# Transformer stack: gated attention, routed experts, small-head attention, routed experts

A Trainium2 kernel in raw Bass, and a series of changes to it. Each change is traced through the code, then its result is given.

The kernel keeps the residual `x` for 1024 tokens in SBUF as eight 128-token tiles and adds to it in four stages: gated attention, an expert layer, a small-head attention and a second expert layer. Each engine has its own instruction stream. The tensor engine turns normalised tiles and multiplies into eight PSUM banks, while the scalar and vector engines read those banks. The gpsimd engine takes powers and products and gathers rows, and the sync engine issues the stores and most of the plain loads. Everything between engines is ordered by counting semaphores such as `xn_ready`, `xnT_ready`, `x_added` and `sd_add`, and the same PSUM banks are reused by successive stages.

## The inputs

The reference program's inputs, by name, type and shape:

~~~text
L0_attn_a_x: float32 [2, 512, 256]
L0_attn_a_w_qkv: float32 [5120, 256]
L0_attn_a_w_o: float32 [256, 2048]
L0_attn_a_q_norm_w: float32 [128]
L0_attn_a_q_norm_b: float32 [128]
L0_attn_a_k_norm_w: float32 [128]
L0_attn_a_k_norm_b: float32 [128]
L0_attn_b_Wq: bfloat16 [256, 256]
L0_attn_b_bq: bfloat16 [256]
L0_attn_b_Wk: bfloat16 [256, 64]
L0_attn_b_bk: bfloat16 [64]
L0_attn_b_Wv: bfloat16 [256, 64]
L0_attn_b_bv: bfloat16 [64]
L0_attn_b_Wo: bfloat16 [256, 256]
L0_ffn_router_w: float32 [64, 256]
L0_ffn_router_bias: float32 [64]
L0_ffn_gate_w: float32 [64, 64, 256]
L0_ffn_up_w: float32 [64, 64, 256]
L0_ffn_down_w: float32 [64, 256, 64]
L0_ffn_sh_gate_w: float32 [2, 256, 256]
L0_ffn_sh_up_w: float32 [2, 256, 256]
L0_ffn_sh_down_w: float32 [2, 256, 256]
~~~

## The kernel

This version passes the check below. Parts that the changes do not touch are left out, as marked.

~~~python
from contextlib import ExitStack
import numpy as np
import concourse.bass as bass
from concourse import mybir
F32 = mybir.dt.float32
BF16 = mybir.dt.bfloat16
U32 = mybir.dt.uint32
ACT = mybir.ActivationFunctionType
ALU = mybir.AluOpType
AX = mybir.AxisListType.X
ds = bass.ds
P = 128
B, S, D = 2, 512, 256
N = B * S
NT = N // P
ST = S // P
KT = D // P
LN_EPS, HEAD_EPS = 1e-5, 1e-6
H, KV, HD = 16, 4, 128
REP = H // KV
QC, KC = REP * HD, HD
COLS = QC + 2 * KC
LAG = REP + 1
BH, BKV, BD = 16, 4, 16
BCOLS = (BH + 2 * BKV) * BD
SPLITS = 8
E, TOPK, F, CAP, SF = 64, 4, 64, 32, 512
SLOTS = E * CAP
EG = P // CAP
GROUPS = E // EG
LOW = 16300
ROUTE = 46
FT = SF // P
FAR = 4096.0
SCORE_AT = [2 * S - P, 2 * S, S, 0]
TURNED_AT = [0, S, 2 * S, 2 * S - P]
WIDE = 2 * S + 2 * P
IN_BANK = [[3], [2, 0], [1]]
NB = len(IN_BANK)
def program(nc, t, out):
    with ExitStack() as ctx:
        def sb(name, shape, dt=F32, stack=ctx):
            return stack.enter_context(nc.sbuf_tensor(name, shape, dt))
        def sem(name):
            return ctx.enter_context(nc.semaphore(name))
        ps = ctx.enter_context(nc.psum_tensor("ps", [P, 8, 512], F32))
        wide = ps[:, 4:7, :].rearrange("p a b -> p (a b)")
        x = sb("x_res", [P, NT, D])
        xn = sb("xn", [P, NT, D])
        xnT = sb("xnT", [P, KT, N])
        ident = sb("ident", [P, P])
        identb = sb("identb", [P, P], BF16)
# ... lines 53 to 135 left out
        QW, KW = BH * BD, BKV * BD
        PAIR = 2 * (QW + KW)
# ... lines 138 to 161 left out
        xn_dram = nc.dram_tensor("xn_rows", [N, D], F32).ap()
        y_dram = nc.dram_tensor("y_rows", [SLOTS, D], F32).ap()
# ... lines 164 to 266 left out
        TILES, HEADS = 2 * KV * ST, 2 * KV * REP
        LAST = HEADS + LAG + 1
        def steps(eng, body):
            first = LAG + 2
            for s in range(first):
                body(s, s)
            with eng.Fori(0, KV - 1) as i:
                for c in range(8):
                    body(i * 8 + (first + c), first + c, i)
            for s in range(first + 8 * (KV - 1), LAST):
                body(s, s)
# ... lines 278 to 285 left out
        TURN_AT = (0, 4, 4, 4)
        TURN_BANKS = ((2, 3, 7), (6, 0, 1))
        MARKED_BY = (0, 0, 0, 1, 2, 4, 6, 8)
        OUT_BANK = (0, 1, 3)
        def first_bank(r):
            return 4 if r < LAG and r % 2 == 1 else 0
        def bank_set(u):
            first = 4 * (u % 2)
            return ps[:, first:first + NB, :].rearrange("p a b -> p (a b)")
        def key_head(r, i):
            return r // 4 if i is None else i + r // 4
        def group_of(r, i):
            return r // 8 if i is None else i + r // 8
        block = ctx.enter_context(nc.Block())
        @block.sync
        def _(sp):
            sp.dma_start(x[:, 0:ST, :], t["x"][0].rearrange("(n p) d -> p n d", p=P)).then_inc(ld_x[0], 16)
            sp.dma_start(x[:, ST:NT, :], t["x"][1].rearrange("(n p) d -> p n d", p=P)).then_inc(ld_x[1], 16)
            sp.dma_start(ident[:], t["ident"]).then_inc(ld_const, 16)
            sp.dma_start(cosf[:], t["cosf"]).then_inc(ld_const, 16)
            sp.dma_start(sinf[:], t["sinf"]).then_inc(ld_const, 16)
            sp.dma_start(nvec[:], t["nvec"]).then_inc(ld_const, 16)
            sp.dma_start(identb[:], t["identb"]).then_inc(ld_const, 16)
            sp.dma_start(maskb[:], t["maskb"]).then_inc(ld_const, 16)
            for g in range(KV):
                if g >= 2:
                    sp.wait_ge(kv_mm, 8 * (g - 1))
                sp.dma_start(wq[:, g % 2], t["w_qkv"][g]).then_inc(ld_wq[g % 2], 16)
                if g >= 2:
                    sp.wait_ge(gate_mm, 8 * (g - 1))
                if g != 1:
                    sp.dma_start(wg[:], t["w_gate"][max(g - 1, 0)]).then_inc(ld_wg, 16)
                if g == 1:
                    sp.dma_start(wo[:], t["w_o"]).then_inc(ld_wo, 16)
            sp.wait_ge(gate_mm, 8 * (KV - 1))
            sp.dma_start(wg[:], t["w_gate"][KV - 1]).then_inc(ld_wg, 16)
            sp.wait_ge(oT_done, HEADS)
            for tile, name in ((wsg, "w_sgate"), (wsu, "w_sup"), (wsd, "w_sdown"), (wr, "w_router"),
                               (rbias, "rbias"), (iota, "iota"), (near, "near"), (number, "number"), (nought, "nought"), (parity, "parity"), (tri, "tri"), (ones, "ones")):
                sp.dma_start(tile[:], t[name]).then_inc(ld_sh, 16)
            sp.dma_start(wgu[:], t["w_gateup"]).then_inc(ld_gu, 16)
            sp.wait_ge(wo_mm, NT)
            sp.dma_start(wd[:], t["w_down"]).then_inc(ld_dn, 16)
            for tile, name in ((bb, "b_bias"), (bcos, "b_cos"), (bsin, "b_sin")):
                sp.dma_start(tile[:], t[name]).then_inc(ld_b, 16)
            def experts(l):
                sp.wait_ge(xn_ready, (2 * l + 2) * NT)
                if l > 0:
                    for g in range(GROUPS):
                        sp.wait_ge(xg_in[g], l * 16)
                sp.dma_start(xn_dram.rearrange("(n p) d -> p n d", p=P), xn[:]).then_inc(xn_out, 16)
                for g in range(GROUPS):
                    sp.wait_ge(yg_done, l * GROUPS + g + 1)
                    sp.dma_start(y_dram[g * P:(g + 1) * P, :], yg[:, g % 2]).then_inc(y_out[g % 2], 16)
            experts(0)
            experts(1)
            sp.wait_ge(x_added, NT * 4)
            sp.dma_start(out.rearrange("b (n p) d -> p (b n) d", p=P), x[:]).then_inc(stored, 16)
            sp.wait_ge(stored, 16)
        @block.gpsimd
        def _(pool):
            pool.memset(half[:], -0.5).then_inc(half_ready, 1)
            pool.wait_ge(half_ready, 1)
            def ln_power(r, b):
                pool.wait_ge(ln_var, 2 * r + b + 1)
                at = slice(b * ST, (b + 1) * ST)
                pool.tensor_tensor(ln_rs[:, at], ln_ve[:, at], half[:, at], ALU.pow).then_inc(ln_rstd, 1)
            for b in range(B):
                ln_power(0, b)
            def step(s, r, i=None):
                if 1 <= r <= TILES:
                    n = (r - 1) % ST
                    pool.wait_ge(norm_done, s * (REP + 1))
                    if r >= 2:
                        pool.wait_ge(rope_done, s - 1)
                    pool.tensor_tensor(ma[:, 0:REP], nq[:, 0:REP], rotA[:, 0, n:n + 1].broadcast_to([P, REP, HD]),
                                       ALU.mult).then_inc(rotA_done, 1)
                    pool.tensor_tensor(ma[:, REP], nq[:, REP], rotA[:, 1, n], ALU.mult).then_inc(rotA_done, 1)
                if r < TILES:
                    pool.wait_ge(st_done, 2 * (s + 1))
                    pool.tensor_tensor(hrs[:], hve[:], half[:, 0:REP + 1], ALU.pow).then_inc(head_pow, 1)
                    pool.wait_ge(head_pow, s + 1)
                    pool.tensor_tensor(hnm[:], hneg[:], hrs[:], ALU.mult).then_inc(head_rs, 1)
            pool.wait_ge(tab_ready, 1)
            steps(pool, step)
            def small_heads():
                pool.memset(bv[:], 0.0).then_inc(bv_zero, 1)
                pool.wait_ge(ld_b, 3 * 16)
                for q in range(NT // 2):
                    pool.wait_ge(b_qkv, q + 1)
                    if q > 0:
                        pool.wait_ge(b_rot, q)
                    for n in range(2):
                        for c, (at, w) in enumerate(((0, QW), (QW, KW))):
                            heads = lambda v: v.rearrange("p (h d) -> p h d", d=BD)
                            tile = (q % 2) * 2 + n
                            pool.tensor_tensor(heads(bt1[:, 2 * at + n * w:2 * at + (n + 1) * w]), heads(bqkv[:, tile, at:at + w]),
                                               bcos[:, tile, c:c + 1].broadcast_to([P, w // BD, BD]), ALU.mult).then_inc(b_cosp, 1)
            def experts(l):
                def hidden(c):
                    pool.wait_ge(sh_act, l * 8 + c + 1)
                    pool.wait_ge(sh_up, l * 8 + c + 1)
                    at = hsh[:, c % FT, (c // FT) * S:(c // FT + 1) * S]
                    pool.tensor_tensor(at, at, hup[:, c], ALU.mult).then_inc(sh_h, 1)
                for b in range(B):
                    ln_power(2 * l + 1, b)
                if l == 0:
                    pool.wait_ge(wo_mm, NT)
                    pool.dma_start(wb[:], t["w_bqkv"]).then_inc(ld_bw, 16)
                    pool.dma_start(wob[:], t["w_bo"]).then_inc(ld_bw, 16)
                for c in range(8):
                    hidden(c)
                pool.wait_ge(tokens_ready, l + 1)
                pool.wait_ge(xn_out, (l + 1) * 16)
                pool.wait_ge(sh_h, (l + 1) * 8)
                for g in range(GROUPS):
                    pool.indirect_dma_start(
                        out=xg[:, g], out_offset=None, in_=xn_dram,
                        in_offset=bass.IndirectOffsetOnAxis(ap=token_of[:, g:g + 1], axis=0),
                        bounds_check=N - 1, oob_is_err=False).then_inc(xg_in[g], 16)
                for i in range(2):
                    pool.wait_ge(y_out[i], (l + 1) * GROUPS // 2 * 16)
                pool.wait_ge(slots_ready, l + 1)
                for n in range(NT):
                    if n >= 2 or l > 0:
                        pool.wait_ge(x_added, 2 * l * NT + NT + n - 1)
                    for j in range(TOPK):
                        pool.indirect_dma_start(
                            out=gath[:, n % 2, j], out_offset=None, in_=y_dram,
                            in_offset=bass.IndirectOffsetOnAxis(ap=slot_of[:, j, n:n + 1], axis=0),
                            bounds_check=SLOTS - 1, oob_is_err=False).then_inc(rows_in[n % 2], 16)
                    if l == 0 and n >= NT - 2:
                        ln_power(2, n - (NT - 2))
            experts(0)
            small_heads()
            experts(1)
        @block.scalar
        def _(act):
            def xnT_copies(r):
                for c in range(NT // 2):
                    act.wait_ge(xn_turned, r * NT + 2 * c + 2)
                    nc.scalar.copy(xnT[:, :, c * 2 * P:(c + 1) * 2 * P].rearrange("p k (n q) -> p n k q", n=2),
                                   ps[:, TURN_AT[r] + c, :].rearrange("p (n k q) -> p n k q", n=2, k=KT)).then_inc(xnT_ready, 1)
            xnT_copies(0)
            for c in range(2):
                act.wait_ge(tab_turned, c + 1)
                nc.scalar.copy(biasT[:, c], ps[:, 4 + c, :]).then_inc(tab_ready, 1)
            def step(s, r, i=None):
                if 1 <= r <= TILES:
                    act.wait_ge(head_rs, s)
                    if r >= 2:
                        act.wait_ge(rope_done, s - 1)
                    bank = first_bank(r - 1)
                    for h in range(REP + 1):
                        src = ps[:, bank, h * HD:(h + 1) * HD] if h < REP else ps[:, bank + 1, 0:HD]
                        nc.scalar.activation(nq[:, h], src, ACT.Identity, bias=hnm[:, h:h + 1],
                                             scale=hrs[:, h:h + 1]).then_inc(norm_done, 1)
                if r >= LAG + 1:
                    act.wait_ge(gate_mm, s - LAG)
                    if r >= LAG + 3:
                        act.wait_ge(oT_done, s - LAG - 2)
                    nc.scalar.activation(gate[:, (r - LAG - 1) % 2], ps[:, 2, :], ACT.Tanh, scale=0.5).then_inc(gate_done, 1)
                if LAG <= r < LAST - 1:
                    kp = (r - LAG) % 2
                    if r >= LAG + 1:
                        act.wait_ge(p_turned, s - LAG)
                    for bank, tiles in enumerate(IN_BANK):
                        act.wait_ge(max_done, (s - LAG) * NB + bank + 1)
                        for i4 in tiles:
                            at = SCORE_AT[i4]
                            op = nc.scalar.activation(probs[:, at:at + (i4 + 1) * P], wide[:, at:at + (i4 + 1) * P],
                                                      ACT.Exp, bias=negmax[:, kp, i4:i4 + 1],
                                                      accum_out=sums[:, kp, i4:i4 + 1])
                        op.then_inc(exp_done, 1)
                if 1 <= r <= TILES:
                    act.wait_ge(kv_mm, s)
                    if r >= LAG + 1:
                        act.wait_ge(pv_mm, s - LAG)
                    nc.scalar.copy(vA[:, ((r - 1) // ST) % 2, (r - 1) % ST],
                                   ps[:, first_bank(r - 1) + 1, KC:2 * KC]).then_inc(v_done, 1)
                if LAG <= r < LAST - 1:
                    act.wait_ge(p_turned, s - LAG + 1)
                    for a, b in ((0, S), (S, 2 * S), (2 * S, WIDE)):
                        nc.scalar.copy(pT[:, a:b], wide[:, a:b]).then_inc(pT_done, 1)
            steps(act, step)
            def small_heads():
                xnT_copies(2)
                act.wait_ge(bv_zero, 1)
                def step(s, r, i=None):
                    if r < BH:
                        if r >= 2:
                            act.wait_ge(b_pturned, s - 1)
                        kp = r % 2
                        banks = bank_set(r)
                        for bank, tiles in enumerate(IN_BANK):
                            act.wait_ge(b_max, s * NB + bank + 1)
                            for i4 in tiles:
                                at = SCORE_AT[i4]
                                op = nc.scalar.activation(bp[:, kp, at:at + (i4 + 1) * P], banks[:, at:at + (i4 + 1) * P],
                                                          ACT.Exp, bias=negmax[:, kp, i4:i4 + 1],
                                                          accum_out=sums[:, kp, i4:i4 + 1])
                            op.then_inc(b_exp, 1)
                    if 1 <= r <= BH:
                        act.wait_ge(b_pturned, s)
                        banks = bank_set(r - 1)
                        for a, z in ((0, S), (S, 2 * S), (2 * S, WIDE)):
                            nc.scalar.copy(bpT[:, (r - 1) % 4, a:z], banks[:, a:z]).then_inc(b_pT, 1)
                    if r >= 5 and (r - 2) % 4 == 3:
                        g = key_head(r - 5, i)
                        act.wait_ge(b_pv, g + (b * BKV + 1))
                        dst = boT[:, g] if i is None else boT[:, ds(g, 1)].rearrange("p a b -> p (a b)")
                        nc.scalar.copy(dst, ps[:, 3, :]).then_inc(b_oT, 1)
                for b in range(B):
# ... lines 499 to 511 left out
                    small_steps(act, b, step)
            def experts(l):
                xnT_copies(2 * l + 1)
                act.wait_ge(shifted, l + 1)
                nc.scalar.activation(ex[:], lg[:], ACT.Exp).then_inc(ex_done, 1)
                for c in range(8):
                    act.wait_ge(sh_mm, (l * 8 + c + 1) * 2 - 1)
                    nc.scalar.activation(hsh[:, c % FT, (c // FT) * S:(c // FT + 1) * S], ps[:, c % 2, :],
                                         ACT.Silu).then_inc(sh_act, 1)
                    act.wait_ge(sh_mm, (l * 8 + c + 1) * 2)
                    if l > 0 and c == 0:
                        act.wait_ge(x_added, (2 * l + 1) * NT)
                    nc.scalar.copy(hup[:, c], ps[:, 2 + c % 2, :]).then_inc(sh_up, 1)
                for it in range(GROUPS + 2):
                    if it < GROUPS:
                        g, u = it, l * GROUPS + it
                        act.wait_ge(xg_turned, u + 1)
                        nc.scalar.copy(xgT[:, g % 2].rearrange("p k s -> p (k s)"),
                                       ps[:, g % 2, 0:KT * P]).then_inc(xgT_done, 1)
                    if 1 <= it <= GROUPS:
                        g, u = it - 1, l * GROUPS + it - 1
                        act.wait_ge(gu_mm, u + 1)
                        if g >= 2:
                            act.wait_ge(hg_done, 2 * u - 2)
                        nc.scalar.activation(gact[:, g % 2], ps[:, 2 + g % 2, 0:F], ACT.Silu).then_inc(gact_done, 1)
                    if it >= 2:
                        g, u = it - 2, l * GROUPS + it - 2
                        act.wait_ge(hg_turned, u + 1)
                        nc.scalar.copy(hgT[:, g % 2], ps[:, 4, 0:P]).then_inc(hgT_done, 1)
            experts(0)
            small_heads()
            experts(1)
        @block.vector
        def _(dve):
            def ln_tile(r, n):
                if r > 0:
                    dve.wait_ge(x_added, (r - 1) * NT + n + 1)
                dve.bn_stats(ln_st[:, n], x[:, n]).then_inc(ln_stats, 1)
            def ln_moments(r, b):
                for n in range(b * ST, (b + 1) * ST):
                    dve.wait_ge(ln_stats, r * NT + n + 1)
                    dve.bn_aggr(ln_mv[:, n], ln_st[:, n]).then_inc(ln_aggr, 1)
                dve.wait_ge(ln_aggr, r * NT + (b + 1) * ST)
                at = slice(b * ST, (b + 1) * ST)
                dve.tensor_scalar(ln_ve[:, at], ln_mv[:, at, 1], LN_EPS, None, ALU.add).then_inc(ln_var, 1)
            def ln_apply(r, b):
                dve.wait_ge(ln_rstd, 2 * r + b + 1)
                for n in range(b * ST, (b + 1) * ST):
                    dve.tensor_scalar(xn[:, n], x[:, n], ln_mv[:, n, 0:1], ln_rs[:, n:n + 1], ALU.subtract,
                                      ALU.mult).then_inc(xn_ready, 1)
            def ln_behind(r, n):
                ln_tile(r, n)
                if n % ST == ST - 1:
                    ln_moments(r, n // ST)
                if n == NT - 2 or n == NT - 1:
                    ln_apply(r, n - (NT - 2))
            for b in range(B):
                dve.wait_ge(ld_x[b], 16)
                for n in range(b * ST, (b + 1) * ST):
                    ln_tile(0, n)
                ln_moments(0, b)
            for b in range(B):
                ln_apply(0, b)
            dve.wait_ge(ld_const, 6 * 16)
            dve.tensor_scalar(nvec[:, 0:2], nvec[:, 0:2], HD ** -0.5, None, ALU.mult).then_inc(tab_step, 1)
# ... lines 577 to 590 left out
                dve.tensor_tensor(halves(ta), halves(cosf[:]), over_tiles(b), ALU.mult).then_inc(tab_step, 1)
                dve.tensor_tensor(halves(tb), halves(sinf[:]), over_tiles(b, True), ALU.mult).then_inc(tab_step, 1)
                done += 4
                dve.wait_ge(tab_step, done)
                dve.tensor_tensor(ta, ta, tb, ALU.add).then_inc(tab_step, 1)
                done += 1
            def add_output(n):
                dve.wait_ge(wo_mm, n + 1)
                dve.tensor_tensor(x[:, n], x[:, n], ps[:, OUT_BANK[n % len(OUT_BANK)], 0:D], ALU.add).then_inc(x_added, 1)
                ln_behind(1, n)
            def step(s, r, i=None):
                J = REP + 1
                def rotated():
                    n = (r - 1) % ST
                    dve.wait_ge(norm_done, s * J)
                    if r >= 2:
                        dve.wait_ge(qk_turned, s - 1)
                    swapped = lambda a: a.rearrange("p h (a b) -> p h a b", a=2)[:, :, ::-1, :]
                    plain = lambda a: a.rearrange("p h (a b) -> p h a b", a=2)
# ... lines 610 to 671 left out
                if r >= LAG + 1:
# ... lines 673 to 678 left out
                    dve.scalar_tensor_tensor(out=dst, in0=gate[:, k % 2], scalar=1.0, in1=ps[:, 7, :], op0=ALU.add,
                                             op1=ALU.mult).then_inc(oT_done, 1)
                if r >= LAST - ST + 1:
                    add_output(r - (LAST - ST + 1))
# ... lines 683 to 691 left out
            def small_heads():
                dve.wait_ge(ld_b, 3 * 16)
                def step(s, r, i=None):
                    if r < BH:
                        banks = bank_set(r)
                        for bank, tiles in enumerate(IN_BANK):
                            dve.wait_ge(b_s, s * NB + bank + 1)
                            for i4 in tiles:
                                at = SCORE_AT[i4]
                                op = dve.tensor_reduce(negmax[:, r % 2, i4:i4 + 1], banks[:, at:at + (i4 + 1) * P], AX,
                                                       ALU.max, negate=True)
                            op.then_inc(b_max, 1)
                    if r < BH:
                        kp = r % 2
                        dve.wait_ge(b_exp, (s + 1) * NB)
                        if r >= 1 or b > 0:
                            dve.wait_ge(b_norm, s * ST)
                        dve.reciprocal(rinv[:], sums[:, kp]).then_inc(b_rinv, 1)
                        dve.wait_ge(b_rinv, s + 1)
                        for i4 in range(ST):
                            at = SCORE_AT[i4]
                            dve.tensor_scalar(bp[:, kp, at:at + (i4 + 1) * P], bp[:, kp, at:at + (i4 + 1) * P],
                                              rinv[:, i4:i4 + 1], None, ALU.mult).then_inc(b_norm, 1)
                    if r % 4 == 3:
                        g = key_head(r, i)
                        dve.wait_ge(b_v, 2 * b + 2)
                        if r > 3 or b > 0:
                            dve.wait_ge(b_pv, g + b * BKV)
                        src = bv[:, :, g] if i is None else bv[:, :, ds(g, 1)].rearrange("p a b c -> p a (b c)")
                        dve.tensor_copy(bvc[:], src).then_inc(b_vc, 1)
                for b in range(B):
                    for q in range(2 * b, 2 * b + 2):
                        dve.wait_ge(b_mm, 2 * q + 2)
                        if q > 1:
                            dve.wait_ge(b_v, q - 1)
                        n = (q % 2) * 2
                        dve.tensor_tensor(bqkv[:, n:n + 2], ps[:, 2 + n:4 + n, 0:BCOLS],
                                          bb[:].unsqueeze(1).broadcast_to([P, 2, BCOLS]), ALU.add).then_inc(b_qkv, 1)
                    for q in range(2 * b, 2 * b + 2):
                        dve.wait_ge(b_qkv, q + 1)
                        if q > 0:
                            dve.wait_ge(b_rot, q)
                        for n in range(2):
                            for c, (at, w) in enumerate(((0, QW), (QW, KW))):
                                heads = lambda v: v.rearrange("p (h u d) -> p h u d", u=2, d=BD // 2)
                                tile = (q % 2) * 2 + n
                                dve.tensor_tensor(heads(bt2[:, 2 * at + n * w:2 * at + (n + 1) * w]),
                                                  heads(bqkv[:, tile, at:at + w])[:, :, ::-1],
                                                  bsin[:, tile, c:c + 1].rearrange("p o (u d) -> p o u d", u=2)
                                                  .broadcast_to([P, w // BD, 2, BD // 2]), ALU.mult).then_inc(b_sinp, 1)
                        dve.wait_ge(b_cosp, 4 * (q + 1))
# ... lines 743 to 764 left out
                            dve.tensor_copy(bqs[:].rearrange("p n h c d -> p (n h) c d")[:, :, 3 * part:3 * part + w],
                                            qv.broadcast_to([P, 2 * BH, w, BD])).then_inc(b_stack, 1)
                            dve.tensor_copy(bks[:].rearrange("p n h c d -> p (n h) c d")[:, :, part::3],
                                            kv.broadcast_to([P, 2 * BKV, w, BD])).then_inc(b_stack, 1)
                    small_steps(dve, b, step)
                    for n in range(ST):
                        dve.wait_ge(b_wo, b * ST + n + 1)
                        at = b * ST + n
                        dve.tensor_tensor(x[:, at], x[:, at], ps[:, n % 2, 0:D], ALU.add).then_inc(x_added, 1)
                        ln_tile(3, at)
                    ln_moments(3, b)
                dve.wait_ge(b_wo, B * ST)
                for b in range(B):
                    ln_apply(3, b)
            def experts(l):
                done = l * ROUTE
                def link(op):
                    nonlocal done
                    done += 1
                    op.then_inc(route, 1)
                def linked():
                    dve.wait_ge(route, done)
                over_e = lambda a: a.unsqueeze(2).broadcast_to([P, NT, E])
# ... lines 788 to 790 left out
                if l == 0:
                    dve.wait_ge(ld_sh, 12 * 16)
                link(dve.tensor_tensor(lb[:], bank, rbias[:].unsqueeze(1).broadcast_to([P, NT, E]), ALU.add))
                linked()
                dve.tensor_tensor(lg[:], bank, over_e(rmax[:]), ALU.subtract).then_inc(shifted, 1)
# ... lines 796 to 802 left out
                linked()
                link(dve.tensor_tensor(hot[:], iota[:].unsqueeze(1).unsqueeze(1).broadcast_to([P, TOPK, NT, E]),
                                       expert[:].unsqueeze(3).broadcast_to([P, TOPK, NT, E]), ALU.is_equal))
                linked()
# ... lines 807 to 821 left out
                for n in range(NT):
                    if n >= 3:
                        dve.wait_ge(mark_used, l * NT + n - 2)
                    dve.tensor_tensor(mark[n % 3], count[:, n].unsqueeze(2).broadcast_to([P, E, CAP]),
                                      near[:].unsqueeze(1).broadcast_to([P, E, CAP]), ALU.is_equal).then_inc(marked, 1)
                dve.wait_ge(mark_used, (l + 1) * NT)
                found = ps[:, 4, 0:2 * GROUPS].rearrange("p (g c) -> p g c", c=2)
# ... lines 829 to 872 left out
                for n in range(NT):
                    dve.wait_ge(sd_mm, l * NT + n + 1)
                    dve.tensor_tensor(x[:, n], x[:, n], ps[:, n % 2, 0:D], ALU.add).then_inc(sd_add, 1)
                    dve.wait_ge(rows_in[n % 2], (l * NT // 2 + n // 2 + 1) * TOPK * 16)
                    dve.wait_ge(sd_add, l * NT + n + 1)
                    for j in range(TOPK):
                        if j > 0:
                            dve.wait_ge(mixed, (l * NT + n) * (TOPK - 1) + j)
                        dve.scalar_tensor_tensor(out=x[:, n], in0=gath[:, n % 2, j], scalar=share[:, j, n:n + 1],
                                                 in1=x[:, n], op0=ALU.mult, op1=ALU.add) \
                            .then_inc(mixed if j < TOPK - 1 else x_added, 1)
                    if l == 0:
                        ln_behind(2, n)
            experts(0)
            small_heads()
            experts(1)
        @block.tensor
        def _(pe):
            def turn_xn(r, b):
                for n in range(b * ST, (b + 1) * ST):
                    pe.wait_ge(xn_ready, r * NT + n + 1)
                    for k in range(KT):
                        at = (n % 2 * KT + k) * P
                        mm = pe.transpose(ps[:, TURN_AT[r] + n // 2, at:at + P], xn[:, n, k * P:(k + 1) * P], ident[:])
                    mm.then_inc(xn_turned, 1)
            pe.wait_ge(ld_const, 6 * 16)
            for b in range(B):
                turn_xn(0, b)
            for c in range(2):
                pe.wait_ge(tab_step, 6 + 5 * c)
                for n in range(ST):
                    mm = pe.transpose(ps[:, 4 + c, n * P:(n + 1) * P], gate[:, 0, n * HD:(n + 1) * HD], ident[:])
                mm.then_inc(tab_turned, 1)
            pe.wait_ge(xnT_ready, NT // 2)
            pe.wait_ge(tab_ready, 2)
            def project(dst, s, r, i, a, b):
                st, n = (r // ST) % 2, r % ST
                col = st * S + n * P
                for k in range(KT):
                    if i is None:
                        w = wq[:, (r // 8) % 2, k, a:b]
                    else:
                        w = wq[:, ds((i + r // 8) % 2, 1), k, a:b].rearrange("p a b -> p (a b)")
                    mm = pe.matmul(dst, xnT[:, k, col:col + P], w, start=(k == 0), stop=(k == KT - 1))
                return mm
            def project_out(n):
                if n == 0:
                    pe.wait_ge(ld_wo, 16)
                    pe.wait_ge(oT_done, HEADS - REP)
                if n == ST:
                    pe.wait_ge(oT_done, HEADS)
                if n >= len(OUT_BANK):
                    pe.wait_ge(x_added, n - len(OUT_BANK) + 1)
                for h in range(H):
                    mm = pe.matmul(ps[:, OUT_BANK[n % len(OUT_BANK)], 0:D], oT[:, h, n // ST, (n % ST) * P:(n % ST + 1) * P],
                                   wo[:, h], start=(h == 0), stop=(h == H - 1))
                mm.then_inc(wo_mm, 1)
            def step(s, r, i=None):
                J = REP + 1
# ... lines 932 to 950 left out
                if r >= LAG + 1:
# ... lines 952 to 955 left out
                    if r >= LAG + 2:
                        pe.wait_ge(oT_done, s - LAG - 1)
                    for j in range(ST):
                        mm = pe.matmul(ps[:, 7, j * P:S], vA[:, st, j], pT[:, TURNED_AT[j]:TURNED_AT[j] + S - j * P],
# ... lines 960 to 991 left out
                if r < LAG:
                    for tile in (0, 1) if r == 0 else (r + 1,) if r + 1 < LAG else ():
                        project_queries(tile, tile)
                        project_keys(tile, tile)
                    if r >= 1:
                        turn_last()
# ... lines 998 to 1004 left out
                if LAG <= r < LAST - 1:
# ... lines 1006 to 1019 left out
                    if r >= LAG + 1:
                        pe.wait_ge(gate_done, s - LAG)
                    for c in range(KT):
                        mm = pe.matmul(ps[:, 2, :], wg[:, c, h * HD:(h + 1) * HD], xnT[:, c, st * S:(st + 1) * S],
                                       start=(c == 0), stop=(c == KT - 1))
                    mm.then_inc(gate_mm, 1)
            steps(pe, step)
            for n in range(ST, NT):
                project_out(n)
            for b in range(B):
                turn_xn(1, b)
            def small_heads():
                def project_small(b):
                    for n in range(ST):
                        m = b * ST + n
                        for k in range(KT):
                            mm = pe.matmul(ps[:, 2 + n, 0:BCOLS], xnT[:, k, m * P:(m + 1) * P], wb[:, k],
                                           start=(k == 0), stop=(k == KT - 1))
                        mm.then_inc(b_mm, 1)
                turn_xn(2, 0)
                pe.wait_ge(xnT_ready, 2 * NT // 2 + ST // 2)
                pe.wait_ge(ld_bw, 2 * 16)
                project_small(0)
                turn_xn(2, 1)
                pe.wait_ge(xnT_ready, 3 * NT // 2)
                def step(s, r, i=None):
                    if r < BH:
                        banks = bank_set(r)
                        for bank, tiles in enumerate(IN_BANK):
                            if r >= 2:
                                pe.wait_ge(b_pT, (s - 2) * 3 + bank + 1)
                            for i4 in tiles:
                                at = SCORE_AT[i4]
                                if i is None:
                                    q, k = bqT[:, r, i4 * P:(i4 + 1) * P], bkT[:, r // 4, 0:(i4 + 1) * P]
                                else:
                                    q = bqT[:, ds(i * 4 + r, 1), i4 * P:(i4 + 1) * P].rearrange("p a b -> p (a b)")
                                    k = bkT[:, ds(i + r // 4, 1), 0:(i4 + 1) * P].rearrange("p a b -> p (a b)")
                                pe.matmul(banks[:, at:at + (i4 + 1) * P], q, k, start=True, stop=False)
                                mm = pe.matmul(banks[:, at + i4 * P:at + (i4 + 1) * P], identb[:], maskb[:], start=False, stop=True)
                            mm.then_inc(b_s, 1)
                    if r >= 5 and (r - 2) % 4 == 3:
                        g = key_head(r - 5, i)
                        pe.wait_ge(b_pT, (s - 1) * 3)
                        pe.wait_ge(b_vc, g + (b * BKV + 1))
                        if r > 5 or b > 0:
                            pe.wait_ge(b_oT, g + b * BKV)
                        for j in range(ST):
                            for h in range(4):
                                at, w = TURNED_AT[j], S - j * P
                                mm = pe.matmul(ps[h * 32:(h + 1) * 32, 3, j * P:S], bvc[:, j], bpT[:, h, at:at + w],
                                               start=(j == 0), stop=(j == ST - 1))
                        mm.then_inc(b_pv, 1)
                    if 1 <= r <= BH:
                        pe.wait_ge(b_norm, s * ST)
                        banks = bank_set(r - 1)
                        for i4 in range(ST):
                            for j in range(i4 + 1):
                                src = SCORE_AT[i4] + j * P
                                at = TURNED_AT[j] + (i4 - j) * P
                                mm = pe.transpose(banks[:, at:at + P], bp[:, (r - 1) % 2, src:src + P], ident[:])
                        mm.then_inc(b_pturned, 1)
                for b in range(B):
                    if b > 0:
                        pe.wait_ge(x_added, 2 * NT + ST * b)
                        project_small(b)
                    for n in range(ST):
                        m = b * ST + n
                        banks = TURN_BANKS[n % 2]
                        pe.wait_ge(b_stack, 6 * (m // 2 + 1))
                        if n >= 2:
                            pe.wait_ge(b_qkT, 3 * (m - 1))
                        for h in range(BH):
                            pe.transpose(ps[:, banks[h // 8], :].bitcast(BF16)[:, (h % 8) * P:(h % 8 + 1) * P],
                                         bqs[:, n % 2, h].rearrange("p a b -> p (a b)"), identb[:])
# ... lines 1095 to 1101 left out
                    for n in range(ST):
                        if n >= 2:
                            pe.wait_ge(x_added, 2 * NT + b * ST + n - 1)
                        for g in range(BKV):
                            mm = pe.matmul(ps[:, n % 2, 0:D], boT[:, g, n * P:(n + 1) * P], wob[:, g],
                                           start=(g == 0), stop=(g == BKV - 1))
                        mm.then_inc(b_wo, 1)
            def experts(l):
                if l > 0:
                    for b in range(B):
                        turn_xn(3, b)
                pe.wait_ge(xnT_ready, (2 * l + 2) * NT // 2)
                if l == 0:
                    pe.wait_ge(ld_sh, 12 * 16)
                for n in range(NT):
                    for k in range(KT):
                        mm = pe.matmul(ps[:, 4, n * E:(n + 1) * E], xnT[:, k, n * P:(n + 1) * P], wr[:, k],
                                       start=(k == 0), stop=(k == KT - 1))
                mm.then_inc(r_mm, 1)
                tile = 0
                for c in range(8):
# ... lines 1123 to 1136 left out
                    while tile < MARKED_BY[c]:
                        pe.wait_ge(marked, l * NT + tile + 1)
                        if tile == 0:
                            pe.matmul(ps[:, 4, 0:2 * GROUPS], identb[:], nought[:], start=True, stop=False)
# ... lines 1141 to 1145 left out
                if l == 0:
                    pe.wait_ge(ld_gu, 16)
                    pe.wait_ge(ld_dn, 16)
                pe.wait_ge(sh_up, (l + 1) * 8)
                pe.wait_ge(tokens_ready, l + 1)
                for it in range(GROUPS + 3):
# ... lines 1152 to 1157 left out
                    if 1 <= it <= GROUPS:
# ... lines 1159 to 1162 left out
                        for k in range(KT):
                            for e in range(EG):
                                mm = pe.matmul(ps[e * CAP:(e + 1) * CAP, 2 + g % 2, 0:2 * F], xgT[:, g % 2, k, e * CAP:(e + 1) * CAP],
                                               wgu[:, k, g * EG + e], start=(k == 0), stop=(k == KT - 1))
                        mm.then_inc(gu_mm, 1)
                    if 2 <= it <= GROUPS + 1:
# ... lines 1169 to 1173 left out
                    if it >= 3:
# ... lines 1175 to 1178 left out
                        for e in range(EG):
                            mm = pe.matmul(ps[e * CAP:(e + 1) * CAP, 6 + g % 2, 0:D], hgT[:, g % 2, e * CAP:(e + 1) * CAP],
                                           wd[:, (g * EG + e) // 2], start=True, stop=True)
                        mm.then_inc(dn_mm, 1)
                pe.wait_ge(sh_h, (l + 1) * 8)
                for n in range(NT):
                    if n >= 2:
                        pe.wait_ge(sd_add, l * NT + n - 1)
                    for f in range(FT):
                        mm = pe.matmul(ps[:, n % 2, 0:D], hsh[:, f, n * P:(n + 1) * P], wsd[:, f],
                                       start=(f == 0), stop=(f == FT - 1))
                    mm.then_inc(sd_mm, 1)
            experts(0)
            small_heads()
            experts(1)
def constants():
    f = np.float32
    inv = f(1) / (f(1e6) ** (np.arange(0, HD, 2, dtype=f) / f(HD)))
    ang = np.outer(np.arange(S, dtype=f), inv).astype(f)
    c, s = np.cos(ang).astype(f), np.sin(ang).astype(f)
    by_tile = lambda a: np.ascontiguousarray(a.reshape(ST, P, -1).transpose(1, 0, 2))
    bf = mybir.dt.np(BF16)
    mask = np.where(np.arange(P)[None, :] > np.arange(P)[:, None], f(-3e38), f(0))
    row = np.arange(P)
# ... lines 1203 to 1206 left out
    return {
        "b_cos": for_both(np.concatenate([bc, bc], 1)),
        "b_sin": for_both(np.concatenate([-bs, bs], 1)),
        "iota": np.tile(np.arange(E, dtype=f), (P, 1)),
        "nought": np.zeros((P, 2 * GROUPS)).astype(bf),
        "near": np.tile(np.arange(CAP, dtype=f) - f(FAR), (P, 1)),
        "number": np.stack([np.tile(np.arange(NT), (P, 1)), np.tile(row[:, None], (1, NT))], 2).astype(f).astype(bf),
        "parity": np.stack([row // CAP % 2 == 0, row // CAP % 2 == 1], 1).astype(f),
        "tri": (row[:, None] < row[None, :]).astype(bf),
        "ones": np.ones((P, P)).astype(bf),
        "ident": np.eye(P, dtype=f),
        "identb": np.eye(P).astype(bf),
# ... lines 1219 to 1254 left out
def kernel(**inputs):
# ... lines 1256 to 1259 left out
    t = {n: nc.dram_tensor(f"in_{n}", a.shape, mybir.dt.from_np(a.dtype), kind="ExternalInput").ap() for n, a in arrays.items()}
    out = nc.dram_tensor("out_x", (B, S, D), F32, kind="ExternalOutput").ap()
# ... lines 1262 to 1265 left out
~~~

## The check

Each version is built for the chip and then run in the instruction-level simulator with its race detector on. The run must end, and the outputs must be finite and agree with the reference within bounds. A version can fail by a data race (a PSUM bank conflict among them), a semaphore race, a deadlock, NaN or inf, wrong values, a read of memory that it has not written, or a refusal by the build. The simulator fills memory that was never written with NaN and refuses most reads of bytes that still belong to an earlier tile.

## Change 1, to the kernel above

This one passes the check and is taken as given; a later change starts from it.

~~~diff
--- before.py
+++ after.py
@@ -37,7 +37,7 @@
 WIDE = 2 * S + 2 * P
 IN_BANK = [[3], [2, 0], [1]]
 NB = len(IN_BANK)
-def program(nc, t, out):
+def program(nc, t, out, upto=4):
     with ExitStack() as ctx:
         def sb(name, shape, dt=F32, stack=ctx):
             return stack.enter_context(nc.sbuf_tensor(name, shape, dt))
@@ -319,15 +319,19 @@
                     sp.dma_start(wo[:], t["w_o"]).then_inc(ld_wo, 16)
             sp.wait_ge(gate_mm, 8 * (KV - 1))
             sp.dma_start(wg[:], t["w_gate"][KV - 1]).then_inc(ld_wg, 16)
-            sp.wait_ge(oT_done, HEADS)
-            for tile, name in ((wsg, "w_sgate"), (wsu, "w_sup"), (wsd, "w_sdown"), (wr, "w_router"),
-                               (rbias, "rbias"), (iota, "iota"), (near, "near"), (number, "number"), (nought, "nought"), (parity, "parity"), (tri, "tri"), (ones, "ones")):
-                sp.dma_start(tile[:], t[name]).then_inc(ld_sh, 16)
-            sp.dma_start(wgu[:], t["w_gateup"]).then_inc(ld_gu, 16)
-            sp.wait_ge(wo_mm, NT)
-            sp.dma_start(wd[:], t["w_down"]).then_inc(ld_dn, 16)
-            for tile, name in ((bb, "b_bias"), (bcos, "b_cos"), (bsin, "b_sin")):
-                sp.dma_start(tile[:], t[name]).then_inc(ld_b, 16)
+            if upto >= 2:
+                sp.wait_ge(oT_done, HEADS)
+                for tile, name in ((wsg, "w_sgate"), (wsu, "w_sup"), (wsd, "w_sdown"), (wr, "w_router"),
+                                   (rbias, "rbias"), (iota, "iota"), (near, "near"), (number, "number"), (nought, "nought"), (parity, "parity"), (tri, "tri"), (ones, "ones")):
+                    sp.dma_start(tile[:], t[name]).then_inc(ld_sh, 16)
+                sp.dma_start(wgu[:], t["w_gateup"]).then_inc(ld_gu, 16)
+                sp.wait_ge(wo_mm, NT)
+                sp.dma_start(wd[:], t["w_down"]).then_inc(ld_dn, 16)
+            if upto >= 3:
+                for tile, name in ((bb, "b_bias"), (bcos, "b_cos"), (bsin, "b_sin")):
+                    sp.dma_start(tile[:], t[name]).then_inc(ld_b, 16)
+            def small_heads():
+                pass
             def experts(l):
                 sp.wait_ge(xn_ready, (2 * l + 2) * NT)
                 if l > 0:
@@ -538,9 +542,12 @@
                         g, u = it - 2, l * GROUPS + it - 2
                         act.wait_ge(hg_turned, u + 1)
                         nc.scalar.copy(hgT[:, g % 2], ps[:, 4, 0:P]).then_inc(hgT_done, 1)
-            experts(0)
-            small_heads()
-            experts(1)
+            if upto >= 2:
+                experts(0)
+            if upto >= 3:
+                small_heads()
+            if upto >= 4:
+                experts(1)
         @block.vector
         def _(dve):
             def ln_tile(r, n):
@@ -597,7 +604,8 @@
             def add_output(n):
                 dve.wait_ge(wo_mm, n + 1)
                 dve.tensor_tensor(x[:, n], x[:, n], ps[:, OUT_BANK[n % len(OUT_BANK)], 0:D], ALU.add).then_inc(x_added, 1)
-                ln_behind(1, n)
+                if upto >= 2:
+                    ln_behind(1, n)
             def step(s, r, i=None):
                 J = REP + 1
                 def rotated():
~~~

## Change 2, to the kernel above

~~~diff
--- before.py
+++ after.py
@@ -37,7 +37,7 @@
 WIDE = 2 * S + 2 * P
 IN_BANK = [[3], [2, 0], [1]]
 NB = len(IN_BANK)
-def program(nc, t, out):
+def program(nc, t, out, upto=4):
     with ExitStack() as ctx:
         def sb(name, shape, dt=F32, stack=ctx):
             return stack.enter_context(nc.sbuf_tensor(name, shape, dt))
@@ -1041,7 +1041,6 @@
                 pe.wait_ge(ld_bw, 2 * 16)
                 project_small(0)
                 turn_xn(2, 1)
-                pe.wait_ge(xnT_ready, 3 * NT // 2)
                 def step(s, r, i=None):
                     if r < BH:
                         banks = bank_set(r)
@@ -1081,6 +1080,7 @@
                         mm.then_inc(b_pturned, 1)
                 for b in range(B):
                     if b > 0:
+                        pe.wait_ge(xnT_ready, 3 * NT // 2)
                         pe.wait_ge(x_added, 2 * NT + ST * b)
                         project_small(b)
                     for n in range(ST):
~~~

The change adds an `upto` argument that nothing shown reads and moves the tensor engine's wait for `xnT_ready` at `3 * NT // 2` from before the `b` loop to the `b > 0` branch. Two things are to be checked: whether `xnT` is complete before `project_small(1)` reads it, and whether `xnT_copies(2)` has read banks 6 and 7 before the `b == 0` transposes write `TURN_BANKS`.

`xnT_copies` increments `xnT_ready` once per copy, four per call, and the calls for r = 0, 1 and 2 bring it to 12. At b = 1 the tensor engine waits for `3 * NT // 2` = 12 before `project_small(b)`, so every column of `xnT` read there has been copied.

`TURN_AT[2]` is 4, so the copies for c = 2 and c = 3 read banks 6 and 7. At b = 0 the tensor engine has waited only for `2 * NT // 2 + ST // 2` = 10, which covers c = 0 and c = 1, banks 4 and 5. Tile n = 0 takes `TURN_BANKS[0]` = (2, 3, 7): sixteen heads through `h // 8` fill 2 and 3, and 7 is the third bank. Its gate on `b_stack` counts vector copies that follow `b_mm`, `b_qkv` and `b_cosp`; none of those follows the copy c = 3.

A transpose can therefore write bank 7 while the scalar engine reads it, which the Trainium skill's PSUM page calls a bank collision. Bank 6 is exposed the same way, one tile later.

Verdict: it fails with a data race.

Result: the version failed with a data race.

~~~text
PsumBankConflict: PSUM bank conflict (core 0): PE WRITE(ps) and the earlier Activation READ(ps) both use PSUM bank 7, partitions 0-31, and nothing orders them: the earlier instruction is Activation instruction #527 and engine PE is only synchronized with Activation instructions through #525. Two engines may not access one 2048-byte PSUM bank within the same 32-partition quadrant at the same time, reads included and whether or not their bytes overlap (here partitions 0-127 on Activation and 0-127 on PE): the bank is one single-ported RAM per partition and the hardware does not arbitrate. On trn2 the NEFF runs to completion and NRT reports TRAINIUM_NC_ERROR_TYPE_PSUM_COLLISION (NRT_EXEC_COMPLETED_WITH_ERR, code 1004), a colliding read can return corrupted data and a colliding Activation or DVE write is mostly dropped; measured for every pairing of a PE write, an Activation read or write and a DVE read or write in one block, clean across quadrants and across banks. Order the two with a semaphore wait, or put them on different banks. (neuron-cc's scheduler fences such pairs, in a pass concourse does not run; Tile serializes the accesses to each PSUM bank.)
[cut]
~~~

## Change 3, on top of change 1

~~~diff
--- before.py
+++ after.py
@@ -341,9 +341,13 @@
                 for g in range(GROUPS):
                     sp.wait_ge(yg_done, l * GROUPS + g + 1)
                     sp.dma_start(y_dram[g * P:(g + 1) * P, :], yg[:, g % 2]).then_inc(y_out[g % 2], 16)
-            experts(0)
-            experts(1)
-            sp.wait_ge(x_added, NT * 4)
+            if upto >= 2:
+                experts(0)
+            if upto >= 3:
+                small_heads()
+            if upto >= 4:
+                experts(1)
+            sp.wait_ge(x_added, NT * upto)
             sp.dma_start(out.rearrange("b (n p) d -> p (b n) d", p=P), x[:]).then_inc(stored, 16)
             sp.wait_ge(stored, 16)
         @block.gpsimd
@@ -393,7 +397,7 @@
                     pool.tensor_tensor(at, at, hup[:, c], ALU.mult).then_inc(sh_h, 1)
                 for b in range(B):
                     ln_power(2 * l + 1, b)
-                if l == 0:
+                if l == 0 and upto >= 3:
                     pool.wait_ge(wo_mm, NT)
                     pool.dma_start(wb[:], t["w_bqkv"]).then_inc(ld_bw, 16)
                     pool.dma_start(wob[:], t["w_bo"]).then_inc(ld_bw, 16)
@@ -418,11 +422,14 @@
                             out=gath[:, n % 2, j], out_offset=None, in_=y_dram,
                             in_offset=bass.IndirectOffsetOnAxis(ap=slot_of[:, j, n:n + 1], axis=0),
                             bounds_check=SLOTS - 1, oob_is_err=False).then_inc(rows_in[n % 2], 16)
-                    if l == 0 and n >= NT - 2:
+                    if l == 0 and upto >= 3 and n >= NT - 2:
                         ln_power(2, n - (NT - 2))
-            experts(0)
-            small_heads()
-            experts(1)
+            if upto >= 2:
+                experts(0)
+            if upto >= 3:
+                small_heads()
+            if upto >= 4:
+                experts(1)
         @block.scalar
         def _(act):
             def xnT_copies(r):
@@ -733,7 +740,7 @@
                         if q > 1:
                             dve.wait_ge(b_v, q - 1)
                         n = (q % 2) * 2
-                        dve.tensor_tensor(bqkv[:, n:n + 2], ps[:, 2 + n:4 + n, 0:BCOLS],
+                        dve.tensor_tensor(bqkv[:, n:n + 2], ps[:, 2 * n:2 * n + 2, 0:BCOLS],
                                           bb[:].unsqueeze(1).broadcast_to([P, 2, BCOLS]), ALU.add).then_inc(b_qkv, 1)
                     for q in range(2 * b, 2 * b + 2):
                         dve.wait_ge(b_qkv, q + 1)
@@ -779,11 +786,14 @@
                         dve.wait_ge(b_wo, b * ST + n + 1)
                         at = b * ST + n
                         dve.tensor_tensor(x[:, at], x[:, at], ps[:, n % 2, 0:D], ALU.add).then_inc(x_added, 1)
-                        ln_tile(3, at)
-                    ln_moments(3, b)
-                dve.wait_ge(b_wo, B * ST)
-                for b in range(B):
-                    ln_apply(3, b)
+                        if upto >= 4:
+                            ln_tile(3, at)
+                    if upto >= 4:
+                        ln_moments(3, b)
+                if upto >= 4:
+                    dve.wait_ge(b_wo, B * ST)
+                    for b in range(B):
+                        ln_apply(3, b)
             def experts(l):
                 done = l * ROUTE
                 def link(op):
@@ -889,11 +899,14 @@
                         dve.scalar_tensor_tensor(out=x[:, n], in0=gath[:, n % 2, j], scalar=share[:, j, n:n + 1],
                                                  in1=x[:, n], op0=ALU.mult, op1=ALU.add) \
                             .then_inc(mixed if j < TOPK - 1 else x_added, 1)
-                    if l == 0:
+                    if l == 0 and upto >= 3:
                         ln_behind(2, n)
-            experts(0)
-            small_heads()
-            experts(1)
+            if upto >= 2:
+                experts(0)
+            if upto >= 3:
+                small_heads()
+            if upto >= 4:
+                experts(1)
         @block.tensor
         def _(pe):
             def turn_xn(r, b):
@@ -1034,22 +1047,14 @@
             steps(pe, step)
             for n in range(ST, NT):
                 project_out(n)
-            for b in range(B):
-                turn_xn(1, b)
+            if upto >= 2:
+                for b in range(B):
+                    turn_xn(1, b)
             def small_heads():
-                def project_small(b):
-                    for n in range(ST):
-                        m = b * ST + n
-                        for k in range(KT):
-                            mm = pe.matmul(ps[:, 2 + n, 0:BCOLS], xnT[:, k, m * P:(m + 1) * P], wb[:, k],
-                                           start=(k == 0), stop=(k == KT - 1))
-                        mm.then_inc(b_mm, 1)
-                turn_xn(2, 0)
-                pe.wait_ge(xnT_ready, 2 * NT // 2 + ST // 2)
+                for b in range(B):
+                    turn_xn(2, b)
+                pe.wait_ge(xnT_ready, 3 * NT // 2)
                 pe.wait_ge(ld_bw, 2 * 16)
-                project_small(0)
-                turn_xn(2, 1)
-                pe.wait_ge(xnT_ready, 3 * NT // 2)
                 def step(s, r, i=None):
                     if r < BH:
                         banks = bank_set(r)
@@ -1090,7 +1095,12 @@
                 for b in range(B):
                     if b > 0:
                         pe.wait_ge(x_added, 2 * NT + ST * b)
-                        project_small(b)
+                    for n in range(ST):
+                        m = b * ST + n
+                        for k in range(KT):
+                            mm = pe.matmul(ps[:, n + n // 2 * 2, 0:BCOLS], xnT[:, k, m * P:(m + 1) * P], wb[:, k],
+                                           start=(k == 0), stop=(k == KT - 1))
+                        mm.then_inc(b_mm, 1)
                     for n in range(ST):
                         m = b * ST + n
                         banks = TURN_BANKS[n % 2]
@@ -1196,9 +1206,12 @@
                         mm = pe.matmul(ps[:, n % 2, 0:D], hsh[:, f, n * P:(n + 1) * P], wsd[:, f],
                                        start=(f == 0), stop=(f == FT - 1))
                     mm.then_inc(sd_mm, 1)
-            experts(0)
-            small_heads()
-            experts(1)
+            if upto >= 2:
+                experts(0)
+            if upto >= 3:
+                small_heads()
+            if upto >= 4:
+                experts(1)
 def constants():
     f = np.float32
     inv = f(1) / (f(1e6) ** (np.arange(0, HD, 2, dtype=f) / f(HD)))
~~~

The change extends the `upto` conditions to the remaining stages, moves the small-head projection to banks 0, 1, 4 and 5 with a matching vector read, and places it after both `turn_xn(2, b)` calls. Two things are to be checked: whether earlier readers of those banks are finished before each `b`'s projection writes them, and whether the `bqkv` add reads the written banks for each `q`.

For b = 0, the last `experts(0)` add, n = 7, takes `sd_add` to 8 and leads to `x_added` at 16. `ln_tile(2, 7)` waits for that 16, and its statistics feed `ln_apply(2, 1)`, which carries `xn_ready` to 24. `turn_xn(2, 1)` waits for 24, so banks 0 and 1 have been read. `xnT_copies(2)` reads banks 4 and 5, and the wait for `3 * NT // 2` = 12 counts every copy.

For b = 1, `x_added` at `2 * NT + ST * b` = 20 includes the four b = 0 adds from banks 0 and 1. Odd heads use banks 4 to 6; the r = 17 step waits for `b_pT` at `(s - 1) * 3`, three copies for each of sixteen heads.

`n + n // 2 * 2` maps tiles 0 to 3 to banks 0, 1, 4 and 5. The add's `2 * n:2 * n + 2` is 0:2 for even q and 4:6 for odd q. `b_mm` at `2 * q + 2` counts every tile up to the last one read. With `upto` at 4 every stage is issued.

Verdict: it passes the check.

Result: the version passed the check.

## Change 4, to the kernel above

~~~diff
--- before.py
+++ after.py
@@ -1033,7 +1033,7 @@
                     for n in range(ST):
                         m = b * ST + n
                         for k in range(KT):
-                            mm = pe.matmul(ps[:, 2 + n, 0:BCOLS], xnT[:, k, m * P:(m + 1) * P], wb[:, k],
+                            mm = pe.matmul(ps[:, n + n // 2 * 2, 0:BCOLS], xnT[:, k, m * P:(m + 1) * P], wb[:, k],
                                            start=(k == 0), stop=(k == KT - 1))
                         mm.then_inc(b_mm, 1)
                 turn_xn(2, 0)
~~~

The change makes `project_small` write its four tiles to PSUM banks 0, 1, 4 and 5 in place of banks 2 to 5. Two things are to be checked: whether the vector engine's shared-expert adds in `experts(0)` have finished reading banks 0 and 1 before `project_small(0)` writes them, and whether the `bqkv` add reads, for each `q`, the banks that the projection fills.

In `experts(0)` the vector engine adds `ps[:, n % 2, 0:D]` into `x`, so n = 6 reads bank 0 and n = 7 reads bank 1. The tensor engine's own gate there, `pe.wait_ge(sd_add, l * NT + n - 1)`, ends at 6 and covers n = 0 to 5. Before `project_small(0)` it runs `turn_xn(2, 0)`, which waits for `xn_ready` up to 20. `ln_behind(2, n)` supplies that count at `n == NT - 2`, inside iteration 6: after the bank 0 add, before the bank 1 add. `xnT_ready` at 10 and `ld_bw` at 32 follow nothing in iteration 7.

Tile 0 is therefore ordered, but tile 1 writes bank 1 with nothing placing it after the n = 7 read. The Trainium skill's PSUM page says such a pair collides and is not arbitrated.

The second place is also broken: for even q the add reads `2 + n:4 + n` = 2:4, while those tiles lie in banks 0 and 1. That add waits for `b_mm` at `2 * q + 2`, so the unordered write to bank 1 comes first.

Verdict: it fails with a data race.

Result: the version failed with a data race.

~~~text
PsumBankConflict: PSUM bank conflict (core 0): PE WRITE(ps) and the earlier DVE READ(ps) both use PSUM bank 1, partitions 0-31, and nothing orders them: the earlier instruction is DVE instruction #1127 and engine PE is only synchronized with DVE instructions through #1126. Two engines may not access one 2048-byte PSUM bank within the same 32-partition quadrant at the same time, reads included and whether or not their bytes overlap (here partitions 0-127 on DVE and 0-127 on PE): the bank is one single-ported RAM per partition and the hardware does not arbitrate. On trn2 the NEFF runs to completion and NRT reports TRAINIUM_NC_ERROR_TYPE_PSUM_COLLISION (NRT_EXEC_COMPLETED_WITH_ERR, code 1004), a colliding read can return corrupted data and a colliding Activation or DVE write is mostly dropped; measured for every pairing of a PE write, an Activation read or write and a DVE read or write in one block, clean across quadrants and across banks. Order the two with a semaphore wait, or put them on different banks. (neuron-cc's scheduler fences such pairs, in a pass concourse does not run; Tile serializes the accesses to each PSUM bank.)
[cut]
~~~
